# A change to a kernel

A Trainium2 kernel in Tile for eight cores. Each change is traced through the code before it is run; then its result is given, and at the end why.

## The inputs

From the reference program:

~~~python
kernel_name = 'mk_seq_postln_d1_jaxref_r8_0f6d5a'
~~~

The reference program's inputs, by name, type and shape, before any split over the cores:

~~~text
L0_attn_x: bfloat16 [2, 1024, 512]
L0_attn_Wq: bfloat16 [512, 512]
L0_attn_Wk: bfloat16 [512, 128]
L0_attn_Wv: bfloat16 [512, 128]
L0_attn_Wo: bfloat16 [512, 512]
L0_ffn_gate_w: bfloat16 [16, 512]
L0_ffn_w_gate_up: bfloat16 [16, 256, 512]
L0_ffn_w_down: bfloat16 [16, 512, 128]
L0_ffn_shared_w_gate_up: bfloat16 [1024, 512]
L0_ffn_shared_w_down: bfloat16 [512, 512]
~~~

## The kernel

This version passes the check below.

~~~python
import numpy as np
import ml_dtypes
from contextlib import ExitStack
import concourse.bass as bass
from concourse import mybir
BF = mybir.dt.bfloat16
F16 = mybir.dt.float16
F32 = mybir.dt.float32
ACTF = mybir.ActivationFunctionType
ALU = mybir.AluOpType
PSUM = bass.MemoryType.PSUM
ALL = ("core_a", "core_b", "hbm")
GROUPS = [list(range(8))]
S = 1024
D = 512
EPS = 1e-5
def input_shard_spec():
    return {
        "L0_attn_x": ("core_a", None, None),
        "L0_ffn_w_gate_up": (ALL, None, None),
        "L0_ffn_w_down": (ALL, None, None),
        "L0_ffn_shared_w_gate_up": (ALL, None),
        "L0_ffn_shared_w_down": (ALL, None),
    }
def _tables():
    inv = 1.0 / 10000.0 ** (np.arange(0, 16, 2, dtype=np.float64) / 16)
    ang = np.arange(S, dtype=np.float64)[None, :] * inv[:, None]
    cos, sin = np.cos(ang), np.sin(ang)
    tab = np.zeros((32, S), np.float64)
    for d in range(16):
        tab[d] = cos[d // 2]
        tab[16 + d] = sin[d // 2] * (1.0 if d % 2 == 0 else -1.0)
    tab = np.tile(tab, (4, 1)).astype(np.float16)
    p = np.arange(128)[:, None]
    i = np.arange(32)[None, :]
    per = []
    for c in range(4):
        mask = (p <= 4 * i + c).astype(ml_dtypes.bfloat16).view(np.float16)
        per.append(np.concatenate([tab[:, 256 * c : 256 * c + 256], tab[:, c::4], mask], 1))
    ident = np.eye(128)
    perm = np.zeros((128, 128))
    for j in range(4):
        for d in range(16):
            perm[32 * j + d, 32 * j + d] = 1
            perm[32 * j + 16 + (d ^ 1), 32 * j + d] = 1
            perm[32 * j + (d ^ 1), 32 * j + 16 + d] = 1
            perm[32 * j + 16 + d, 32 * j + 16 + d] = 1
    cst = np.concatenate([ident, perm], 1).astype(ml_dtypes.bfloat16)
    return np.ascontiguousarray(np.stack(per)), cst
def kernel(tc, ins, outs):
    nc = tc.nc
    x, Wq, Wk, Wv, Wo = (ins["L0_attn_" + n] for n in ("x", "Wq", "Wk", "Wv", "Wo"))
    gate_w, wgu, wd, sgu, sd = (
        ins["L0_ffn_" + n] for n in ("gate_w", "w_gate_up", "w_down", "shared_w_gate_up", "shared_w_down")
    )
    out = outs[0]
    per, cst = _tables()
    per_d = nc.inline_tensor(per, name="per_c")
    cst_d = nc.inline_tensor(cst, name="cst_c")
    pid = nc.partition_id()
    c = pid % 4
    ab = pid // 4
    with ExitStack() as st:
        const = st.enter_context(tc.tile_pool(name="const", bufs=1))
        work = st.enter_context(tc.tile_pool(name="work", bufs=2))
        early_cm = tc.tile_pool(name="early", bufs=1)
        early = early_cm.__enter__()
        misc = st.enter_context(tc.tile_pool(name="misc", bufs=2, space=PSUM))
        ybank = st.enter_context(tc.tile_pool(name="ybank", bufs=1, space=PSUM))
        start_cm = tc.tile_pool(name="start", bufs=5, space=PSUM, reuse_waits="tile")
        startp = start_cm.__enter__()
        st.enter_context(tc.manual_schedule(engines={mybir.EngineType.PE, mybir.EngineType.Pool}))
        def mt(shape, dt=F32):
            return misc.tile(shape, dt, tag="m", name="m")
        def ps_tile(shape, dt=F32):
            return startp.tile(shape, dt, tag="p", name="p")
        kg = [const.tile([128, 8, 256], F16, name=f"kg{G}") for G in range(2)]
        vg = const.tile([128, 8, 256], F16, name="vg")
        gs = const.tile([128, 8, 768], BF, name="gs")
        ge = [const.tile([128, 8, 1536], BF, name=f"ge{e}") for e in range(2)]
        every = [const.tile([128, 8, D], BF, name="ev0")] + [
            const.tile([128, 8, D // 2], BF, name=f"ev{h}") for h in (1, 2)
        ]
        shared = [kg[0], vg, kg[1], gs, *ge, *every]
        cc = st.enter_context(
            tc.collective(replica_groups=GROUPS, shared_outs=[t[:] for t in shared], sems=9)
        )
        def allgather(n, src):
            dst = shared[n]
            inc = cc.remote_dma_broadcast_einops(
                dst[:], src, remote_sem=cc.sems[n], repeat="R p f -> S p R f"
            )
            cc.wait_inc(cc.sems[n], inc, acquire=[dst[:]])
        cs = const.tile([128, 256], BF, name="cs")
        nc.scalar.dma_start(out=cs[:], in_=cst_d[:, :])
        ident, perm = cs[:, 0:128], cs[:, 128:256]
        wk = early.tile([128, 4, 128], BF, name="wk")
        nc.scalar.dma_start(out=wk[:], in_=Wk[:, :].rearrange("(k p) n -> p k n", p=128))
        xk = early.tile([128, 2, D], BF, name="xk")
        nc.sync.dma_start(
            out=xk[:], in_=x[0, :, :].rearrange("(c b p) h -> c p b h", c=4, p=128)[bass.ds(c, 1)].squeeze(0)
        )
        pc = const.tile([128, 544], F16, name="pc")
        nc.gpsimd.dma_start(out=pc[:], in_=per_d[:, :, :][bass.ds(c, 1)].squeeze(0))
        tk, tq, mk = pc[:, 0:256], pc[:, 256:512], pc[:, 512:544].bitcast(BF)
        xo = const.tile([128, 2, D], BF, name="xo")
        nc.gpsimd.dma_start(
            out=xo[:], in_=x[0, :, :].rearrange("(t p c) h -> c p t h", c=4, p=128)[bass.ds(c, 1)].squeeze(0)
        )
        wv = early.tile([128, 4, 128], BF, name="wv")
        nc.sync.dma_start(out=wv[:], in_=Wv[:, :].rearrange("(k p) n -> p k n", p=128))
        wq = early.tile([128, 4, 512], BF, name="wq")
        nc.sync.dma_start(out=wq[:], in_=Wq[:, :].rearrange("(k p) n -> p k n", p=128))
        sgu_n = early.tile([128, D], BF, name="sgu_n")
        nc.sync.dma_start(out=sgu_n[:], in_=sgu[:, :])
        sd_n = early.tile([64, D], BF, name="sd_n")
        nc.sync.dma_start(out=sd_n[:], in_=sd[:, :])
        gu_n = early.tile([128, 4, D], BF, name="gu_n")
        nc.sync.dma_start(out=gu_n[:], in_=wgu[:, :, :].rearrange("e (b p) h -> p (e b) h", p=128))
        wd_n = early.tile([128, 8, 128], BF, name="wd_n")
        nc.sync.dma_start(out=wd_n[:], in_=wd[:, :, :].rearrange("e (b p) i -> p (e b) i", p=128))
        gw_n = early.tile([16, D], BF, name="gw_n")
        nc.sync.dma_start(out=gw_n[:], in_=gate_w[:, :])
        wo = const.tile([128, 4, D], BF, name="wo")
        nc.sync.dma_start(out=wo[:], in_=Wo[:, :].rearrange("(k p) n -> p k n", p=128))
        zz = early.tile([128, 512], BF, name="zz")
        nc.vector.memset(zz[:], 0.0)
        pw = const.tile([128, 1], F32, name="pw")
        nc.gpsimd.memset(pw[:], -0.5)
        vaug = const.tile([128, 8, 8, 32], F16, name="vaug")
        nc.gpsimd.memset(vaug[:], 1.0)
        wps = ps_tile([128, 512])
        for _ in range(9):
            nc.tensor.matmul(wps[:], zz[:, 0:128], zz[:], start=True, stop=True)
        wkd = early.tile([128, 32, 2, 16], BF, name="wkd")
        wqd = early.tile([128, 32, 2, 16, 4], BF, name="wqd")
        wkd_v = wkd[:].rearrange("p (k G j) s d -> p k G (j s d)", k=4, G=2)
        wqd_v = wqd[:].rearrange("p (k G j) s d e -> p k G e (j s d)", k=4, G=2)
        for s_, eng in ((0, nc.vector.tensor_copy), (1, nc.scalar.copy)):
            eng(wkd[:, :, s_, :], wk[:].rearrange("p k (g d) -> p (k g) d", d=16))
        def xposes(dst, src):
            ps = ps_tile([128, 2, 4, 128], BF)
            for b in range(2):
                for k in range(4):
                    nc.tensor.transpose(ps[:, b, k, :], src[:, b, 128 * k : 128 * k + 128], ident)
            dv = dst[:].rearrange("p k (b t) -> p b k t", b=2)
            nc.vector.tensor_copy(dv[:, 0], ps[:, 0])
            nc.scalar.copy(dv[:, 1], ps[:, 1])
        xkT = early.tile([128, 4, 256], BF, name="xkT")
        xposes(xkT, xk)
        kab = early.tile([128, 2, 256], F16, name="kab")
        ps = ps_tile([128, 2, 256])
        for G in range(2):
            for k in range(4):
                nc.tensor.matmul(ps[:, G, :], wkd_v[:, k, G], xkT[:, k, :], start=k == 0, stop=k == 3)
        nc.vector.tensor_mul(kab[:], ps[:], tk.unsqueeze(1).to_broadcast([128, 2, 256]))
        psv = ps_tile([128, 2, 128])
        for b in range(2):
            for k in range(4):
                nc.tensor.matmul(
                    psv[:, b, :], xkT[:, k, 128 * b : 128 * b + 128], wv[:, k, :], start=k == 0, stop=k == 3
                )
        ps = ps_tile([128, 512])
        nc.tensor.matmul(ps[:], perm, kab[:].rearrange("p G t -> p (G t)"), start=True, stop=True)
        km = [early.tile([128, 256], F16, name=f"km{G}") for G in range(2)]
        vm = early.tile([128, 256], F16, name="vm")
        nc.vector.tensor_copy(km[0][:], ps[:, 0:256])
        nc.scalar.copy(vm[:], psv[:].rearrange("p b n -> p (b n)"))
        nc.scalar.copy(km[1][:], ps[:, 256:512])
        xoT = early.tile([128, 4, 256], BF, name="xoT")
        xposes(xoT, xo)
        wq_r = wq[:].rearrange("p k (g e d) -> p (k g) d e", e=4, d=16)
        nc.gpsimd.tensor_copy(wqd[:, :, 0, :, :], wq_r)
        nc.scalar.copy(wqd[:, :, 1, :, :], wq_r)
        allgather(0, km[0][:])
        allgather(1, vm[:])
        allgather(2, km[1][:])
        ms = early.tile([128, 768], BF, name="ms")
        ps = ps_tile([128, 768], BF)
        for k in range(4):
            nc.tensor.transpose(ps[:, 128 * k : 128 * k + 128], sgu_n[:, 128 * k : 128 * k + 128], ident)
        for s in range(4):
            nc.tensor.transpose(
                ps[:, 512 + 64 * s : 576 + 64 * s], sd_n[:, 128 * s : 128 * s + 128], ident[0:64, 0:64]
            )
        nc.vector.tensor_copy(ms[:], ps[:])
        allgather(3, ms[:])
        QT = const.tile([128, 2, 4, 256], F16, name="QT")
        for G in range(2):
            for e2 in range(2):
                ps = ps_tile([128, 2, 256])
                for e in range(2):
                    for k in range(4):
                        nc.tensor.matmul(
                            ps[:, e, :], wqd_v[:, k, G, 2 * e2 + e], xoT[:, k, :], start=k == 0, stop=k == 3
                        )
                nc.vector.tensor_mul(
                    QT[:, G, 2 * e2 : 2 * e2 + 2, :], ps[:], tq.unsqueeze(1).to_broadcast([128, 2, 256])
                )
        idf = const.tile([128, 128], F32, name="idf")
        nc.vector.tensor_copy(idf[:], ident)
        ident16 = const.tile([128, 128], F16, name="ident16")
        nc.vector.tensor_copy(ident16[:], ident)
        ident16 = ident16[:]
        KT = const.tile([128, 2, S], F16, name="KT")
        ktv = KT[:].rearrange("p G (r t) -> p G r t", r=4)
        for G in range(2):
            kgb = kg[G][:].rearrange("p (a r) f -> p a r f", a=2)[:, bass.ds(ab, 1)].squeeze(1)
            nc.vector.tensor_copy(ktv[:, G], kgb)
        vgb = vg[:].rearrange("p (a r) f -> p a r f", a=2)[:, bass.ds(ab, 1)].squeeze(1)
        vgb = vgb.rearrange("p r (b g d) -> p (r b) g d", b=2, g=8)
        nc.vector.tensor_copy(vaug[:, :, :, 0:16], vgb)
        me = [early.tile([128, 1536], BF, name=f"me{e}") for e in range(2)]
        gT = const.tile([128, 4, 16], F32, name="gT")
        def expert_chunks():
            for e in range(2):
                ps = mt([128, 4, 2, 128], BF)
                for k in range(4):
                    for b in range(2):
                        nc.tensor.transpose(ps[:, k, b, :], gu_n[:, 2 * e + b, 128 * k : 128 * k + 128], ident)
                    if k == 1:
                        yield
                nc.vector.tensor_copy(me[e][:, 0:1024], ps[:].rearrange("p k b i -> p (k b i)"))
                yield
                ps = mt([128, 512], BF)
                for b in range(4):
                    nc.tensor.transpose(ps[:, 128 * b : 128 * b + 128], wd_n[:, 4 * e + b, :], ident)
                nc.vector.tensor_copy(me[e][:, 1024:1536], ps[:])
                allgather(4 + e, me[e][:])
                yield
            ps = mt([128, 4, 16], BF)
            for k in range(4):
                nc.tensor.transpose(ps[:, k, :], gw_n[:, 128 * k : 128 * k + 128], ident[0:16, 0:16])
            nc.vector.tensor_copy(gT[:], ps[:])
            yield
        sgu_g = gs[:, :, 0:512].rearrange("p r (k i) -> p r k i", k=4)
        sd_g = gs[:, :, 512:768].rearrange("p r (s h) -> p s r h", s=4)
        gu_g = [g[:, :, 0:1024].rearrange("p r (k i) -> p r k i", k=4) for g in ge]
        wd_g = [g[:, :, 1024:1536] for g in ge]
        start_cm.__exit__(None, None, None)
        def units(half):
            nkb = 4 if half == 0 else 8
            return [(half, G, kb) for G in range(2) for kb in range(nkb)]
        class Attn:
            def __init__(self, spool, pvpool):
                self.spool, self.pvpool = spool, pvpool
                self.pts = {}
            def geom(self, u):
                half, G, kb = u
                off = max(0, 32 * kb - 128 * half)
                return half, G, kb, off, 128 - off, 32 * kb >= 128 * half
            def scores(self, u, jp):
                half, G, kb, off, n, diag = self.geom(u)
                sp = self.spool.tile([128, 2, 512], F32, name="sp")
                spv = sp[:, :, 0 : 4 * n].rearrange("p a (e n) -> p a e n", e=4)
                for a in range(2):
                    j = 2 * jp + a
                    nc.tensor.matmul(
                        spv[:, a],
                        KT[32 * j : 32 * j + 32, G, 128 * kb : 128 * kb + 128],
                        QT[32 * j : 32 * j + 32, G, :, 128 * half + off : 128 * half + 128],
                        start=True,
                        stop=True,
                    )
                pt = work.tile([128, 2, 4, n], BF, name="pt", tag="pt", bufs=6, padded_shape=[128, 2, 4, 128])
                nc.scalar.activation(pt[:], spv, ACTF.Exp, scale=0.25)
                if diag:
                    nc.vector.tensor_mul(
                        pt[:, :, :, 0:32],
                        pt[:, :, :, 0:32],
                        mk.unsqueeze(1).unsqueeze(1).to_broadcast([128, 2, 4, 32]),
                    )
                self.pts[u, jp] = pt
            def values(self, u):
                half, G, kb, off, n, diag = self.geom(u)
                last = kb == (3 if half == 0 else 7)
                if kb == 0:
                    self.pv = self.pvpool.tile([128, 4, 128], F32, name="pv")
                for j in range(4):
                    nc.tensor.matmul(
                        self.pv[32 * j : 32 * j + 32, :, off:128],
                        vaug[:, kb, 4 * G + j, :],
                        self.pts[u, j // 2][:, j % 2],
                        start=kb == 0,
                        stop=last,
                    )
                if last:
                    ou = work.tile([128, 4, 128], F32, name="ou")
                    nc.vector.tensor_copy(ou[:], self.pv[:])
                    return ou
        def layernorm(dst, src, lo=0, hi=None):
            stt = work.tile([128, 6], F32, name="stt")
            nc.vector.bn_stats(stt[:], src)
            mv = work.tile([128, 2], F32, name="mv")
            nc.vector.bn_aggr(mv[:], stt[:])
            rstd = work.tile([128, 1], F32, name="rstd")
            nc.gpsimd.tensor_scalar_add(rstd[:], mv[:, 1:2], EPS)
            nc.gpsimd.tensor_tensor(rstd[:], rstd[:], pw[:], ALU.pow)
            for d, s in zip(dst, [src] if len(dst) == 1 else [src[:, 0:256], src[:, 256:512]]):
                nc.vector.tensor_scalar(d, s, mv[:, 0:1], rstd[:], ALU.subtract, ALU.mult)
        class Post:
            def __init__(self, half, alloc):
                self.half, self.alloc = half, alloc
                self.on = work.tile([128, 2, 4, 4, 16], F16, name="on")
            def norm(self, G, ou):
                ps = self.alloc([128, 4, 128], F32)
                for e in range(4):
                    nc.tensor.transpose(ps[:, e, :], ou[:, e, :], idf[:])
                pv = ps[:].rearrange("p e (j s) -> p j e s", j=4)
                rs = work.tile([128, 4, 4], F32, name="rs")
                nc.vector.reciprocal(rs[:], pv[:, :, :, 16])
                nc.vector.tensor_mul(
                    self.on[:, G], pv[:, :, :, 0:16], rs[:].unsqueeze(3).to_broadcast([128, 4, 4, 16])
                )
            def flip(self):
                of = self.on[:].rearrange("p G j e d -> p (G j e d)")
                ps = self.alloc([128, 4, 128], F16)
                idh = ident16
                for k in range(4):
                    nc.tensor.transpose(ps[:, k, :], of[:, 128 * k : 128 * k + 128], idh)
                oT = work.tile([128, 4, 128], F16, name="oT")
                nc.vector.tensor_copy(oT[:], ps[:])
                self.oT = oT
            def proj(self):
                ps = self.alloc([128, 512], F32)
                for k in range(4):
                    nc.tensor.matmul(ps[:], self.oT[:, k, :], wo[:, k, :], start=k == 0, stop=k == 3)
                r = work.tile([128, 512], F32, name="r", tag="r")
                nc.vector.tensor_add(r[:], ps[:], xo[:, self.half, :])
                self.x1 = work.tile([128, 512], F32, name="x1")
                layernorm([self.x1[:]], r[:])
            def xT(self):
                ps = self.alloc([128, 4, 128], F32)
                for k in range(4):
                    nc.tensor.transpose(ps[:, k, :], self.x1[:, 128 * k : 128 * k + 128], idf[:])
                self.x1T = work.tile([128, 4, 128], F16, name="x1T")
                x1Tf = self.x1Tf = work.tile([128, 4, 128], F32, name="x1Tf", bufs=1)
                nc.vector.tensor_copy(x1Tf[:], ps[:])
                nc.vector.tensor_copy(self.x1T[:], x1Tf[:])
            def route(self):
                lg = self.alloc([128, 16], F32)
                for k in range(4):
                    nc.tensor.matmul(lg[:], self.x1Tf[:, k, :], gT[:, k, :], start=k == 0, stop=k == 3)
                l = work.tile([128, 16], F32, name="l")
                nc.vector.tensor_copy(l[:], lg[:])
                m8 = work.tile([128, 8], F32, name="m8")
                nc.vector.max(m8[:], l[:])
                nm = work.tile([128, 1], F32, name="nm")
                nc.vector.tensor_scalar_mul(nm[:], m8[:, 0:1], -1.0)
                p = work.tile([128, 16], F32, name="p")
                nc.scalar.activation(p[:], l[:], ACTF.Exp, bias=nm[:])
                pm = work.tile([128, 16], F32, name="pm")
                den = work.tile([128, 1], F32, name="den")
                nc.vector.scalar_tensor_tensor(
                    pm[:], l[:], m8[:, 1:2], p[:], ALU.is_ge, ALU.mult, accum_out=den[:]
                )
                rd = work.tile([128, 1], F32, name="rd")
                nc.vector.reciprocal(rd[:], den[:])
                self.cb = work.tile([128, 16], BF, name="cb")
                nc.vector.tensor_scalar(self.cb[:], pm[:], rd[:], 0.5, ALU.mult, ALU.mult)
            def cT(self):
                ps = self.alloc([16, 128], BF)
                nc.tensor.transpose(ps[:], self.cb[:], ident)
                self.cbT = work.tile([16, 128], BF, name="cbT")
                nc.vector.tensor_copy(self.cbT[:], ps[:])
                self.cw = work.tile([128, 2, 8, 128], BF, name="cw")
            def cwb(self, q):
                ps = self.alloc([128, 4, 128], F32)
                for i in range(4):
                    e = 2 * (4 * (q % 2) + i) + q // 2
                    nc.tensor.matmul(ps[:, i, :], ident[0:16, e : e + 1].to_broadcast([16, 128]), self.cbT[:], start=True, stop=True)
                nc.vector.tensor_copy(self.cw[:, q // 2, 4 * (q % 2) : 4 * (q % 2) + 4, :], ps[:])
        class Ffn:
            def __init__(self, post, gpool, ypool):
                self.post, self.gpool, self.ypool = post, gpool, ypool
                self.gu = []
            def gate_up(self, batch, which, q):
                if q == 0:
                    self.gu = self.gu[:which] + [self.gpool()]
                dst = self.gu[which]
                for k in range(4):
                    if batch == 0:
                        lw = sgu_g[:, 4 * which + q, k, :]
                    else:
                        lw = gu_g[(batch - 1) // 2][:, 4 * ((batch - 1) % 2) + q, k, 128 * which : 128 * which + 128]
                    nc.tensor.matmul(
                        dst[:, 128 * q : 128 * q + 128], lw, self.post.x1T[:, k, :], start=k == 0, stop=k == 3
                    )
                if q < 3:
                    return
                if which == 0:
                    th = work.tile([128, 512], BF, name="th")
                    nc.scalar.activation(th[:], dst, ACTF.Tanh, scale=0.5)
                    self.s2 = work.tile([128, 512], BF, name="s2")
                    nc.vector.scalar_tensor_tensor(self.s2[:], th[:], 1.0, dst, ALU.add, ALU.mult)
                    return
                a = work.tile([128, 4, 128], BF, name="a")
                af = a[:].rearrange("p e t -> p (e t)")
                if batch == 0:
                    nc.vector.scalar_tensor_tensor(af, self.s2[:], 0.5, dst, ALU.mult, ALU.mult)
                else:
                    s3 = work.tile([128, 512], BF, name="s3")
                    nc.vector.tensor_mul(s3[:], self.s2[:], dst)
                    b = batch - 1
                    cwv = self.post.cw[:, b // 2, 4 * (b % 2) : 4 * (b % 2) + 4, :]
                    nc.vector.tensor_mul(af, s3[:], cwv.rearrange("p e t -> p (e t)"))
                self.a = a
            def down(self, batch, q, a):
                if batch == 0:
                    if q == 0:
                        self.y = self.ypool()
                    rhs = sd_g[:, q]
                else:
                    b = batch - 1
                    rhs = wd_g[b // 2][:, 4 * (b % 2) + q, :]
                nc.tensor.matmul(
                    self.y, a[:, q, :], rhs, start=batch == 0 and q == 0, stop=batch == 4 and q == 3
                )
            def chunks(self, p):
                side = [p.route, None, None, p.cT, None] + [lambda q=q: p.cwb(q) for q in range(4)]
                prev = None
                for batch in range(6):
                    ch = []
                    if batch < 5:
                        ch += [("g", batch, w, q) for w in range(2) for q in range(4)]
                    if prev is not None:
                        pa = prev
                        dn = [("d", batch - 1, q, pa) for q in range(4)]
                        ch = ch[0:4] + dn + ch[4:] if batch < 5 else dn
                    for i, t in enumerate(ch):
                        if t[0] == "g":
                            self.gate_up(*t[1:])
                        else:
                            self.down(*t[1:])
                        if side and i != 7 and not (t[0] == "g" and i < 3):
                            f = side.pop(0)
                            if f:
                                f()
                        yield
                    prev = self.a
            def finish(self, pieces):
                r2 = work.tile([128, 512], F32, name="r2", tag="r")
                nc.vector.tensor_add(r2[:], self.y, self.post.x1[:])
                fin = work.tile([128, 512], BF, name="fin")
                w = 512 // len(pieces)
                parts = [fin[:, w * i : w * i + w] for i in range(len(pieces))]
                layernorm(parts, r2[:])
                half = self.post.half
                for i, (n, part) in enumerate(zip(pieces, parts)):
                    allgather(n, part)
                for i, n in enumerate(pieces):
                    for b in range(2):
                        nc.sync.dma_start(
                            out=out[b, 512 * half : 512 * half + 512, w * i : w * i + w].rearrange(
                                "(p c) h -> p c h", c=4
                            ),
                            in_=shared[n][:, 4 * b : 4 * b + 4, :],
                        )
        def take(gen, n):
            for _ in range(n):
                if next(gen, "end") == "end":
                    return False
            return True
        post = [Post(0, mt), Post(1, None)]
        def ytile():
            return ybank.tile([128, 512], F32, tag="y", name="y")[:]
        fA = Ffn(post[0], lambda: mt([128, 512])[:], ytile)
        ous = []
        def filler_a():
            p = post[0]
            for st_ in (lambda: p.norm(0, ous[0]), lambda: p.norm(1, ous[1]), None, p.flip, p.proj, None, None, None, p.xT):
                if st_:
                    st_()
                yield
            yield from fA.chunks(p)
        seq = units(0) + units(1)
        n_a = len(units(0))
        ex = expert_chunks()
        fill = filler_a()
        with tc.tile_pool(name="spool", bufs=2, space=PSUM, reuse_waits="tile") as spool, tc.tile_pool(
            name="pvpool", bufs=1, space=PSUM, reuse_waits="tile"
        ) as pvpool:
            at = Attn(spool, pvpool)
            at.scores(seq[0], 0)
            at.scores(seq[0], 1)
            at.scores(seq[1], 0)
            for i, u in enumerate(seq):
                if i + 1 < len(seq):
                    at.scores(seq[i + 1], 1)
                ou = at.values(u)
                if ou is not None:
                    ous.append(ou)
                if i + 2 < len(seq):
                    at.scores(seq[i + 2], 0)
                if i < n_a - 1:
                    take(ex, 2)
                else:
                    take(fill, 2)
        with tc.tile_pool(name="xpool", bufs=5, space=PSUM, reuse_waits="tile") as xpool:
            def xt(shape, dt=F32):
                return xpool.tile(shape, dt, tag="x", name="x")
            p = post[1]
            p.alloc = xt
            p.norm(0, ous[2])
            p.norm(1, ous[3])
            take(fill, 4)
            p.flip()
            take(fill, 2)
            p.proj()
            take(fill, 12)
            p.xT()
            take(fill, 6)
            fB = Ffn(p, lambda: xt([128, 512])[:], ytile)
            while take(fill, 1):
                pass
            fA.finish([6])
            for _ in fB.chunks(p):
                pass
            fB.finish([7, 8])
        early_cm.__exit__(None, None, None)
~~~

## The check

Each version is built for the chip and then run in the instruction-level simulator with its race detector on. The run must end, and the outputs must be finite and agree with the reference within bounds. A version can fail by a data race, a semaphore race, a deadlock, NaN or inf, wrong values, a read of memory that it has not written, or a refusal by the build. The simulator fills memory that was never written with NaN and refuses most reads of bytes that still belong to an earlier tile. Tile gives a tile its slot at its first write; tiles of one tag take their slots in the order in which the code first writes them, while other ready work may be reordered; a deadlock over slots is found when the kernel is built. The race detector takes semaphore waits and drains, with what follows from them, as order. Queue order serves between TensorE's matmuls and transposes, except in the row-tile case below; on another engine it does not order a compute instruction's write after an earlier compute instruction's read, whatever the distance. It also counts as data races, when nothing orders them, two engines on one PSUM bank and 32-partition quadrant, reads included; two matmuls from different row tiles of one tiling mode into one bank and quadrant; and two Pool instructions in which different Q7 cores both read or both write the same 16 partitions, the cores being counted from each operand's start partition. A wait on an engine's compute instruction covers its earlier compute instructions. Most reads of SBUF or PSUM bytes last written under another tensor's name are refused, padding included.

## Change 1, to the kernel above

~~~diff
--- before.py
+++ after.py
@@ -6,6 +6,7 @@
 BF = mybir.dt.bfloat16
 F16 = mybir.dt.float16
 F32 = mybir.dt.float32
+E = mybir.EngineType
 ACTF = mybir.ActivationFunctionType
 ALU = mybir.AluOpType
 PSUM = bass.MemoryType.PSUM
@@ -69,7 +70,7 @@
         ybank = st.enter_context(tc.tile_pool(name="ybank", bufs=1, space=PSUM))
         start_cm = tc.tile_pool(name="start", bufs=5, space=PSUM, reuse_waits="tile")
         startp = start_cm.__enter__()
-        st.enter_context(tc.manual_schedule(engines={mybir.EngineType.PE, mybir.EngineType.Pool}))
+        st.enter_context(tc.manual_schedule(engines={E.PE, E.Pool, E.DVE, E.Activation}))
         def mt(shape, dt=F32):
             return misc.tile(shape, dt, tag="m", name="m")
         def ps_tile(shape, dt=F32):
@@ -100,17 +101,17 @@
         nc.sync.dma_start(
             out=xk[:], in_=x[0, :, :].rearrange("(c b p) h -> c p b h", c=4, p=128)[bass.ds(c, 1)].squeeze(0)
         )
+        wv = early.tile([128, 4, 128], BF, name="wv")
+        nc.sync.dma_start(out=wv[:], in_=Wv[:, :].rearrange("(k p) n -> p k n", p=128))
         pc = const.tile([128, 544], F16, name="pc")
-        nc.gpsimd.dma_start(out=pc[:], in_=per_d[:, :, :][bass.ds(c, 1)].squeeze(0))
+        nc.sync.dma_start(out=pc[:], in_=per_d[:, :, :][bass.ds(c, 1)].squeeze(0))
         tk, tq, mk = pc[:, 0:256], pc[:, 256:512], pc[:, 512:544].bitcast(BF)
+        wq = early.tile([128, 4, 512], BF, name="wq")
+        nc.sync.dma_start(out=wq[:], in_=Wq[:, :].rearrange("(k p) n -> p k n", p=128))
         xo = const.tile([128, 2, D], BF, name="xo")
-        nc.gpsimd.dma_start(
+        nc.sync.dma_start(
             out=xo[:], in_=x[0, :, :].rearrange("(t p c) h -> c p t h", c=4, p=128)[bass.ds(c, 1)].squeeze(0)
         )
-        wv = early.tile([128, 4, 128], BF, name="wv")
-        nc.sync.dma_start(out=wv[:], in_=Wv[:, :].rearrange("(k p) n -> p k n", p=128))
-        wq = early.tile([128, 4, 512], BF, name="wq")
-        nc.sync.dma_start(out=wq[:], in_=Wq[:, :].rearrange("(k p) n -> p k n", p=128))
         sgu_n = early.tile([128, D], BF, name="sgu_n")
         nc.sync.dma_start(out=sgu_n[:], in_=sgu[:, :])
         sd_n = early.tile([64, D], BF, name="sd_n")
@@ -138,43 +139,65 @@
         wqd_v = wqd[:].rearrange("p (k G j) s d e -> p k G e (j s d)", k=4, G=2)
         for s_, eng in ((0, nc.vector.tensor_copy), (1, nc.scalar.copy)):
             eng(wkd[:, :, s_, :], wk[:].rearrange("p k (g d) -> p (k g) d", d=16))
+        wqd_g = wqd[:].rearrange("p (k G j) s d e -> p G s k j d e", k=4, G=2)
+        wq_g = wq[:].rearrange("p k (G j e d) -> p G k j d e", G=2, j=4, e=4)
+        def dup_q(eng, G, s_):
+            for k in range(4):
+                eng(wqd_g[:, G, s_, k], wq_g[:, G, k])
         def xposes(dst, src):
-            ps = ps_tile([128, 2, 4, 128], BF)
-            for b in range(2):
-                for k in range(4):
-                    nc.tensor.transpose(ps[:, b, k, :], src[:, b, 128 * k : 128 * k + 128], ident)
-            dv = dst[:].rearrange("p k (b t) -> p b k t", b=2)
-            nc.vector.tensor_copy(dv[:, 0], ps[:, 0])
-            nc.scalar.copy(dv[:, 1], ps[:, 1])
+            for b, eng in ((0, nc.vector.tensor_copy), (1, nc.scalar.copy)):
+                ps = ps_tile([128, 4, 128], BF)
+                for k in range(4):
+                    nc.tensor.transpose(ps[:, k, :], src[:, b, 128 * k : 128 * k + 128], ident)
+                eng(dst[:, :, 128 * b : 128 * b + 128], ps[:])
         xkT = early.tile([128, 4, 256], BF, name="xkT")
         xposes(xkT, xk)
         kab = early.tile([128, 2, 256], F16, name="kab")
-        ps = ps_tile([128, 2, 256])
         for G in range(2):
+            ps = ps_tile([128, 256])
             for k in range(4):
-                nc.tensor.matmul(ps[:, G, :], wkd_v[:, k, G], xkT[:, k, :], start=k == 0, stop=k == 3)
-        nc.vector.tensor_mul(kab[:], ps[:], tk.unsqueeze(1).to_broadcast([128, 2, 256]))
+                nc.tensor.matmul(ps[:], wkd_v[:, k, G], xkT[:, k, :], start=k == 0, stop=k == 3)
+            nc.vector.tensor_mul(kab[:, G], ps[:], tk)
         psv = ps_tile([128, 2, 128])
         for b in range(2):
             for k in range(4):
                 nc.tensor.matmul(
                     psv[:, b, :], xkT[:, k, 128 * b : 128 * b + 128], wv[:, k, :], start=k == 0, stop=k == 3
                 )
-        ps = ps_tile([128, 512])
-        nc.tensor.matmul(ps[:], perm, kab[:].rearrange("p G t -> p (G t)"), start=True, stop=True)
         km = [early.tile([128, 256], F16, name=f"km{G}") for G in range(2)]
         vm = early.tile([128, 256], F16, name="vm")
-        nc.vector.tensor_copy(km[0][:], ps[:, 0:256])
-        nc.scalar.copy(vm[:], psv[:].rearrange("p b n -> p (b n)"))
-        nc.scalar.copy(km[1][:], ps[:, 256:512])
-        xoT = early.tile([128, 4, 256], BF, name="xoT")
-        xposes(xoT, xo)
-        wq_r = wq[:].rearrange("p k (g e d) -> p (k g) d e", e=4, d=16)
-        nc.gpsimd.tensor_copy(wqd[:, :, 0, :, :], wq_r)
-        nc.scalar.copy(wqd[:, :, 1, :, :], wq_r)
+        for G, eng in ((0, nc.vector.tensor_copy), (1, nc.scalar.copy)):
+            ps = ps_tile([128, 256])
+            nc.tensor.matmul(ps[:], perm, kab[:, G], start=True, stop=True)
+            if G == 1:
+                nc.scalar.copy(vm[:], psv[:].rearrange("p b n -> p (b n)"))
+            eng(km[G][:], ps[:])
         allgather(0, km[0][:])
         allgather(1, vm[:])
         allgather(2, km[1][:])
+        dup_q(nc.vector.tensor_copy, 0, 0)
+        dup_q(nc.scalar.copy, 0, 1)
+        xoT = early.tile([128, 4, 256], BF, name="xoT")
+        xposes(xoT, xo)
+        dup_q(nc.gpsimd.tensor_copy, 1, 0)
+        dup_q(nc.scalar.copy, 1, 1)
+        QT = const.tile([128, 2, 4, 256], F16, name="QT")
+        def q_chunks(G, alloc):
+            for e2 in range(2):
+                ps = alloc([128, 2, 256])
+                for e in range(2):
+                    for k in range(4):
+                        nc.tensor.matmul(
+                            ps[:, e, :], wqd_v[:, k, G, 2 * e2 + e], xoT[:, k, :], start=k == 0, stop=k == 3
+                        )
+                    if e == 0:
+                        yield
+                nc.vector.tensor_mul(
+                    QT[:, G, 2 * e2 : 2 * e2 + 2, :], ps[:], tq.unsqueeze(1).to_broadcast([128, 2, 256])
+                )
+                yield
+        for _ in q_chunks(0, ps_tile):
+            pass
         ms = early.tile([128, 768], BF, name="ms")
         ps = ps_tile([128, 768], BF)
         for k in range(4):
@@ -183,36 +206,24 @@
             nc.tensor.transpose(
                 ps[:, 512 + 64 * s : 576 + 64 * s], sd_n[:, 128 * s : 128 * s + 128], ident[0:64, 0:64]
             )
-        nc.vector.tensor_copy(ms[:], ps[:])
+        nc.scalar.copy(ms[:], ps[:])
         allgather(3, ms[:])
-        QT = const.tile([128, 2, 4, 256], F16, name="QT")
-        for G in range(2):
-            for e2 in range(2):
-                ps = ps_tile([128, 2, 256])
-                for e in range(2):
-                    for k in range(4):
-                        nc.tensor.matmul(
-                            ps[:, e, :], wqd_v[:, k, G, 2 * e2 + e], xoT[:, k, :], start=k == 0, stop=k == 3
-                        )
-                nc.vector.tensor_mul(
-                    QT[:, G, 2 * e2 : 2 * e2 + 2, :], ps[:], tq.unsqueeze(1).to_broadcast([128, 2, 256])
-                )
-        idf = const.tile([128, 128], F32, name="idf")
-        nc.vector.tensor_copy(idf[:], ident)
-        ident16 = const.tile([128, 128], F16, name="ident16")
-        nc.vector.tensor_copy(ident16[:], ident)
-        ident16 = ident16[:]
         KT = const.tile([128, 2, S], F16, name="KT")
         ktv = KT[:].rearrange("p G (r t) -> p G r t", r=4)
-        for G in range(2):
+        def keys(G):
             kgb = kg[G][:].rearrange("p (a r) f -> p a r f", a=2)[:, bass.ds(ab, 1)].squeeze(1)
             nc.vector.tensor_copy(ktv[:, G], kgb)
+        keys(0)
         vgb = vg[:].rearrange("p (a r) f -> p a r f", a=2)[:, bass.ds(ab, 1)].squeeze(1)
         vgb = vgb.rearrange("p r (b g d) -> p (r b) g d", b=2, g=8)
         nc.vector.tensor_copy(vaug[:, :, :, 0:16], vgb)
+        idf = const.tile([128, 128], F32, name="idf")
+        ident16 = const.tile([128, 128], F16, name="ident16")
         me = [early.tile([128, 1536], BF, name=f"me{e}") for e in range(2)]
         gT = const.tile([128, 4, 16], F32, name="gT")
         def expert_chunks():
+            yield from q_chunks(1, mt)
+            keys(1)
             for e in range(2):
                 ps = mt([128, 4, 2, 128], BF)
                 for k in range(4):
@@ -232,6 +243,8 @@
             for k in range(4):
                 nc.tensor.transpose(ps[:, k, :], gw_n[:, 128 * k : 128 * k + 128], ident[0:16, 0:16])
             nc.vector.tensor_copy(gT[:], ps[:])
+            nc.vector.tensor_copy(idf[:], ident)
+            nc.vector.tensor_copy(ident16[:], ident)
             yield
         sgu_g = gs[:, :, 0:512].rearrange("p r (k i) -> p r k i", k=4)
         sd_g = gs[:, :, 512:768].rearrange("p r (s h) -> p s r h", s=4)
@@ -264,16 +277,18 @@
                     )
                 pt = work.tile([128, 2, 4, n], BF, name="pt", tag="pt", bufs=6, padded_shape=[128, 2, 4, 128])
                 nc.scalar.activation(pt[:], spv, ACTF.Exp, scale=0.25)
-                if diag:
-                    nc.vector.tensor_mul(
-                        pt[:, :, :, 0:32],
-                        pt[:, :, :, 0:32],
-                        mk.unsqueeze(1).unsqueeze(1).to_broadcast([128, 2, 4, 32]),
-                    )
                 self.pts[u, jp] = pt
             def values(self, u):
                 half, G, kb, off, n, diag = self.geom(u)
                 last = kb == (3 if half == 0 else 7)
+                if diag:
+                    for jp in range(2):
+                        pt = self.pts[u, jp]
+                        nc.vector.tensor_mul(
+                            pt[:, :, :, 0:32],
+                            pt[:, :, :, 0:32],
+                            mk.unsqueeze(1).unsqueeze(1).to_broadcast([128, 2, 4, 32]),
+                        )
                 if kb == 0:
                     self.pv = self.pvpool.tile([128, 4, 128], F32, name="pv")
                 for j in range(4):
@@ -296,8 +311,10 @@
             rstd = work.tile([128, 1], F32, name="rstd")
             nc.gpsimd.tensor_scalar_add(rstd[:], mv[:, 1:2], EPS)
             nc.gpsimd.tensor_tensor(rstd[:], rstd[:], pw[:], ALU.pow)
-            for d, s in zip(dst, [src] if len(dst) == 1 else [src[:, 0:256], src[:, 256:512]]):
-                nc.vector.tensor_scalar(d, s, mv[:, 0:1], rstd[:], ALU.subtract, ALU.mult)
+            def apply():
+                for d, s in zip(dst, [src] if len(dst) == 1 else [src[:, 0:256], src[:, 256:512]]):
+                    nc.vector.tensor_scalar(d, s, mv[:, 0:1], rstd[:], ALU.subtract, ALU.mult)
+            return apply
         class Post:
             def __init__(self, half, alloc):
                 self.half, self.alloc = half, alloc
@@ -315,7 +332,7 @@
             def flip(self):
                 of = self.on[:].rearrange("p G j e d -> p (G j e d)")
                 ps = self.alloc([128, 4, 128], F16)
-                idh = ident16
+                idh = ident16[:]
                 for k in range(4):
                     nc.tensor.transpose(ps[:, k, :], of[:, 128 * k : 128 * k + 128], idh)
                 oT = work.tile([128, 4, 128], F16, name="oT")
@@ -328,8 +345,9 @@
                 r = work.tile([128, 512], F32, name="r", tag="r")
                 nc.vector.tensor_add(r[:], ps[:], xo[:, self.half, :])
                 self.x1 = work.tile([128, 512], F32, name="x1")
-                layernorm([self.x1[:]], r[:])
+                self.ln = layernorm([self.x1[:]], r[:])
             def xT(self):
+                self.ln()
                 ps = self.alloc([128, 4, 128], F32)
                 for k in range(4):
                     nc.tensor.transpose(ps[:, k, :], self.x1[:, 128 * k : 128 * k + 128], idf[:])
@@ -349,6 +367,9 @@
                 nc.vector.tensor_scalar_mul(nm[:], m8[:, 0:1], -1.0)
                 p = work.tile([128, 16], F32, name="p")
                 nc.scalar.activation(p[:], l[:], ACTF.Exp, bias=nm[:])
+                self.rt = l, m8, p
+            def route2(self):
+                l, m8, p = self.rt
                 pm = work.tile([128, 16], F32, name="pm")
                 den = work.tile([128, 1], F32, name="den")
                 nc.vector.scalar_tensor_tensor(
@@ -386,13 +407,15 @@
                     nc.tensor.matmul(
                         dst[:, 128 * q : 128 * q + 128], lw, self.post.x1T[:, k, :], start=k == 0, stop=k == 3
                     )
+                if which == 1 and q == 1:
+                    self.s2 = work.tile([128, 512], BF, name="s2")
+                    nc.vector.scalar_tensor_tensor(self.s2[:], self.th[:], 1.0, self.gu[0], ALU.add, ALU.mult)
                 if q < 3:
                     return
                 if which == 0:
                     th = work.tile([128, 512], BF, name="th")
                     nc.scalar.activation(th[:], dst, ACTF.Tanh, scale=0.5)
-                    self.s2 = work.tile([128, 512], BF, name="s2")
-                    nc.vector.scalar_tensor_tensor(self.s2[:], th[:], 1.0, dst, ALU.add, ALU.mult)
+                    self.th = th
                     return
                 a = work.tile([128, 4, 128], BF, name="a")
                 af = a[:].rearrange("p e t -> p (e t)")
@@ -417,7 +440,7 @@
                     self.y, a[:, q, :], rhs, start=batch == 0 and q == 0, stop=batch == 4 and q == 3
                 )
             def chunks(self, p):
-                side = [p.route, None, None, p.cT, None] + [lambda q=q: p.cwb(q) for q in range(4)]
+                side = [p.route, None, p.route2, p.cT, None] + [lambda q=q: p.cwb(q) for q in range(4)]
                 prev = None
                 for batch in range(6):
                     ch = []
@@ -432,7 +455,7 @@
                             self.gate_up(*t[1:])
                         else:
                             self.down(*t[1:])
-                        if side and i != 7 and not (t[0] == "g" and i < 3):
+                        if side and (batch, i) > (0, 0) and i < (8, 4, 0)[min(batch, 2)]:
                             f = side.pop(0)
                             if f:
                                 f()
@@ -444,7 +467,7 @@
                 fin = work.tile([128, 512], BF, name="fin")
                 w = 512 // len(pieces)
                 parts = [fin[:, w * i : w * i + w] for i in range(len(pieces))]
-                layernorm(parts, r2[:])
+                layernorm(parts, r2[:])()
                 half = self.post.half
                 for i, (n, part) in enumerate(zip(pieces, parts)):
                     allgather(n, part)
@@ -461,6 +484,8 @@
                 if next(gen, "end") == "end":
                     return False
             return True
+        def yalloc(shape, dt=F32):
+            return ybank.tile(shape, dt, tag="y", name="y")
         post = [Post(0, mt), Post(1, None)]
         def ytile():
             return ybank.tile([128, 512], F32, tag="y", name="y")[:]
@@ -472,6 +497,7 @@
                 if st_:
                     st_()
                 yield
+            p.alloc = yalloc
             yield from fA.chunks(p)
         seq = units(0) + units(1)
         n_a = len(units(0))
@@ -493,7 +519,7 @@
                 if i + 2 < len(seq):
                     at.scores(seq[i + 2], 0)
                 if i < n_a - 1:
-                    take(ex, 2)
+                    take(ex, 3 if i < 2 else 2)
                 else:
                     take(fill, 2)
         with tc.tile_pool(name="xpool", bufs=5, space=PSUM, reuse_waits="tile") as xpool:
~~~

### Trace

1. Hunks in the diff's order.
 - `E` alias; `manual_schedule` now also covers DVE and Activation.
 - `wv`, `pc`, `wq`, `xo` loads: `pc` and `xo` move from gpsimd to sync, and the order changes.
 - `dup_q`: the `wqd` fill is split by G, s and k. `xposes`: one PSUM tile per b. `kab` and perm: one tile per G. The `wqd` fill now follows the gathers.
 - `q_chunks`: QT for G=0 through `ps_tile`, for G=1 through `mt` inside `expert_chunks`.
 - `ms` is copied on ACT; `keys(G)` is split; `idf` and `ident16` are written at the end of `expert_chunks`.
 - The mask moves from `scores` to `values`; `layernorm` returns `apply`; `route` is split into `route`/`route2`.
 - `s2` moves to which 1, q 1; the `side` condition is new; `yalloc` puts post 0's route, cT and cwb on tag "y"; `take(ex, 3 if i < 2 else 2)`.

2. Written order on DVE and ACT. Data edges point backwards in program order, so a cycle would need a tile whose first write waits on a release placed later in the code. The main tags are therefore counted below. DVE blocks at `keys(0)` on gather 0, but the copy `eng(km[G][:], ps[:])` for G=0 comes earlier on DVE, and `vm` and `km[1]` come earlier on ACT. Every core thus sends before it waits, and no loop between cores forms.

3. Loads. `pc` is F16 from an F16 table and `xo` is BF from the same `x` that `xk` already loads on sync with `bass.ds(c, 1)`. No cast is involved, and the Trainium skill (DMA page) ties only cast and accumulate to the gpsimd path. Legal.

4. `dup_q` indices. `wqd_g[:, G, s_, k]` is [128,4,16,4] with steps j 128, d 4, e 1. `wq_g[:, G, k]` has steps j 64, d 1, e 16. The old `(g e d)` with g = 4G+j gives the same source offset, 256G+64j+16e+d. The writers are G0 s0 DVE, G0 s1 ACT, G1 s0 Pool and G1 s1 ACT: all four (G, s) pairs, four k each, on disjoint bytes. The Pool copies all start at partition 0, so each core stays on its own partitions. All fills precede the first `wqd_v` read of their G.

5. Tag "p", 5 slots, in first-write order: wps 0, xk0 1, xk1 2, kab0 3, kab1 4, psv 5, perm0 6, perm1 7, xo0 8, xo1 9, q 10, q 11, ms 12. psv needs wps, which has only matmuls. perm0 and perm1 need xk0 and xk1, copied already. xo0 and xo1 need the kab products. q 10 needs psv, read by the `vm` copy; q 11 needs perm0; ms needs perm1. Every release is earlier in the code. The largest tile is 2 KiB, one bank. The banks are misc 2 + y 1 + start 5 = 8.

6. `xposes` writes `dst[:, :, 128 * b : 128 * b + 128]` from [128,4,128], the same bytes as the old `dv[:, b]`. DVE and ACT now read different banks, which removes a shared bank. In `kab[:, G]`, `ps[:]` and `tk` are all [128,256]. The mixed F16/BF perm matmul keeps its operand dtypes.

7. Are `QT[:, 1]` and `KT[:, 1]` written before their first read? The first G=1 score is seq[4] = (0,1,0). It is traced at i=2 by `at.scores(seq[i + 2], 0)`, after takes of 3+3 = 6. `q_chunks(1, mt)` yields four times, so `keys(1)` runs on take 5. Both writes precede that read in program order, with one take to spare. At the old rate of two, only four takes would have run; the `3 if i < 2` is what closes this.

8. Rest of `expert_chunks`: 4 + 3 + 3 + 1 = 11 yields. The takes reach 12 at i=4, so `gT`, `idf` and `ident16` are written there. Their first reader, `norm(0, ous[0])`, is at i=7. Half-filled `mt` tiles across a yield share no bank with `sp` or `pv`. In `q_chunks`, the e=1 start clears the bits of the finished e=0 group but not its data, as the Trainium skill (PSUM page) states, so e=0 survives.

9. Mask in `values`. Before `values(i)` the live `pt` tiles are both of unit i and both of unit i+1, four of 6 slots. The mask runs once per diagonal unit, before the matmuls that read `self.pts[u, j // 2]`. For half 0 all four kb are diagonal with n from 128 to 32, so `0:32` is in range. The ACT write, DVE rewrite and PE read are all traced edges.

10. Could `pv` or `ou` lock? `pv` has one slot. Its next first write, at the following kb == 0, waits for the `ou` copy traced at the end of the previous group. `ou` 2 (i=15) needs `norm(0, ous[0])`, traced at i=7. Both point backwards.

11. Tag "y", one slot: is any cwb traced after y is first written? In batch 0, side runs at i=1..7: route, None, route2, cT, None, cwb0, cwb1. In batch 1, i=0 gives cwb2 and i=1 gives cwb3; the list is then empty. The downs start at i=4 of batch 1, where `self.y = self.ypool()`. Each earlier tile is evacuated inside its own method (`l`, `cbT`, `cw`). So the accumulating y comes after all of them, and its first matmul has start over all 128 partitions.

12. Tag "m" in Ffn A: only gu tiles remain, alternating g0 and g1 over 2 slots. g0 of the next batch needs the readers of the previous g0: `th` at which 0, q 3 and `s2` at which 1, q 1, both earlier. g1 needs the `a` computation at which 1, q 3, also earlier. `self.gu[0]` survives `self.gu[:which]` for which 1, and `self.s2` is set before its use at q 3.

13. Tag "x" in Ffn B, 5 slots: g0, lg, g1, cT, cwb0, cwb1, g0', cwb2, cwb3. cwb1, at i=7, comes after the last reads of lg, of cT and of g0, the last by `s2` at i=5. g0', cwb2 and cwb3 come after the last read of g1, by `a` at i=7 of batch 0. Nothing waits forward. B's y waits for A's y, whose last read is in `fA.finish([6])`, traced before.

14. cw timing: batch 1 reads slice (0, 0:4), written by cwb0; batch 2 uses cwb1; batches 3 and 4 use cwb2 and cwb3. All are written by batch 1, i=1. `cb` is written in route2 at i=3 and read by cT at i=4.

15. Deferred `apply`. `proj` stores `self.ln`, and `xT` calls it before reading `x1`. Between these, `r`, `mv` and `rstd` (2 slots each) must live; in post 1 `take(fill, 12)` separates them, and no layernorm falls inside because `fA.finish` comes later. In `finish`, `layernorm(parts, r2[:])()` applies before the gathers. `l, m8, p` between route and route2 have 2 slots and one live set.

16. x1Tf has one slot: post 1's xT writes it. Post 0's route is filler step 11, while attention alone makes 34 filler steps from i=7 to i=23. It is read long before.

17. Pool order: memsets, gathers 0 to 2, the four G1 copies, gather 3, then 4 and 5. Even if `wait_inc` sits on Pool, gather 3's source needs only PE and ACT work that does not need later Pool work: QT for G=0, traced in between, uses only `wqd` G0, filled by DVE and ACT. SBUF tiles do not grow.

18. Forecast. The riskiest changes are the single-slot "y" sharing and the first G=1 read of KT/QT. The first closes at batch 1, i=4, where the y allocation follows cwb3 at i=1; the second closes with `take(ex, 3 if i < 2 else 2)`, six takes against five needed. No fault was found. The residual doubt is about unseen effects of fixing the order on two more engines. The version is expected to pass.

Verdict before the run: it passes the check (chance of passing: 90 in 100).

### Result

The version passed the check.

## Why change 1 passed

A near version read memory that it had not written, or went out of bounds:

~~~text
concourse.bass_interp.WorkerFailure: Worker process crashed during simulation: 1 (exit code 1), 2 (exit code 1), 3 (exit code 1), 4 (exit code 1), 5 (exit code 1), 6 (exit code 1), 7 (exit code 1), 8 (exit code 1)
Worker 1 raised RuntimeError: Attempt to read data for sbuf tensor KT_293 (id: 41) accessed memory that's uninitialized
(The other workers' errors are in this exception's `raised`, and on stderr.)
~~~

From that version to this one:

~~~diff
--- before.py
+++ after.py
@@ -520,5 +520,5 @@
                     at.scores(seq[i + 2], 0)
                 if i < n_a - 1:
-                    take(ex, 2)
+                    take(ex, 3 if i < 2 else 2)
                 else:
                     take(fill, 2)
~~~

The riskiest place is the second half of the keys. The change moves `keys(1)` and the G=1 part of `QT` into `expert_chunks`, which is advanced a few steps per attention unit. The first G=1 read is `at.scores(seq[i + 2], 0)` at i=2, since seq[4] is (0, 1, 0), and it stands before the take of that same trip.

`q_chunks(1, mt)` yields four times, and `keys(1)` runs only on the fifth take. With `take(ex, 3 if i < 2 else 2)` six takes are done by then, so both `QT[:, 1]` and `KT[:, 1]` are written earlier in program order and the matmul gets its edges.

The near version's `take(ex, 2)` gives four. The fourth take includes the last G=1 `tensor_mul` into `QT`, so `QT` is complete, but `keys(1)` has not been written yet. The message names exactly that: `KT_293`, "accessed memory that's uninitialized". The rule comes from the code and this message: a read written before its producer has nothing to wait for. The starting kernel was safe because its `for G in range(2):` copy into `ktv` was finished before any score.

The "y" slot also holds: cwb3 runs at i=1 of batch 1, and the accumulator is first taken at i=4.

The trace in hindsight. The forecast was right. Step 7 decided it: six takes against the five that `keys(1)` needs, and it stated that the old rate would give only four, which is the near version's failure. Recounted: 4 + 3 + 3 + 1 = 11 yields, the eleventh at i=4; 34 filler steps from i=7 to i=23; nine side entries ending at batch 1, i=1; the tag "p" and "x" orders over 5 slots.

Step 17 hedged on whether `wait_inc` sits on Pool; by default it executes nothing and holds no engine, so the hedge was unneeded. Step 18's doubt about fixing the order on DVE and Activation is settled for the simulator by the pass; a chip run is not run.

To carry over. When a producer is moved into a generator that is advanced step by step between consumers, count the yields before the write against the steps taken before the first read in written order, including whether that trip's own advance comes after the read.
